# A change to a kernel

A Trainium2 kernel in raw Bass. Each change is traced through the code before it is run; then its result is given, and at the end why.

## The inputs

From the reference program:

~~~python
kernel_name = 'mk_decoder_preln_d1_seqx_r8_5c9738'
~~~

The reference program's inputs, by name, type and shape:

~~~text
x: float32 [4, 512, 128]
ctx_1024: float32 [4, 77, 128]
L0_attn_Wu: float32 [256, 128]
L0_attn_bu: float32 [256]
L0_attn_Wv: float32 [256, 128]
L0_attn_bv: float32 [256]
L0_attn_Wo: float32 [128, 256]
L0_attn_bo: float32 [128]
L0_attn_zero: float32 [8, 1]
L0_attn_pos: float32 [8, 255]
L0_xattn_Wq: float32 [128, 16, 64]
L0_xattn_Wk: float32 [128, 16, 64]
L0_xattn_Wv: float32 [128, 16, 64]
L0_xattn_Wo: float32 [16, 64, 128]
L0_xattn_proj: float32 [128, 64]
L0_ffn_router_w: float32 [8, 128]
L0_ffn_w_gate: float32 [8, 256, 128]
L0_ffn_w_up: float32 [8, 256, 128]
L0_ffn_w_down: float32 [8, 128, 256]
~~~

## The kernel

This version passes the check below. Parts that the changes do not touch are left out, as marked.

~~~python
import concourse.bass as bass
from concourse import mybir
from contextlib import ExitStack
F32 = mybir.dt.float32
F32R = mybir.dt.float32r
BF16 = mybir.dt.bfloat16
I32 = mybir.dt.int32
U32 = mybir.dt.uint32
ALU = mybir.AluOpType
ACT = mybir.ActivationFunctionType
AX = mybir.AxisListType
P = 128
NB = 4
POS = 512
# ... lines 15 to 19 left out
H, DH, M = 16, 64, 128
HA = P + 2
G = 4
NG = H // G
UNITS = H // 2
LAG = 3
E, HID = 8, 256
TOKENS = NB * POS
TOPK = 2
CAP = TOKENS
ROW = P + 2
PAD_ROW = E * CAP
BLOCKS = 40
RING = 8
EARLY = 2 * RING
LATE = BLOCKS - EARLY
EBITS = 3
LN_EPS = 1e-5
RMS_EPS = 1e-8
RELU_EPS = 1e-3
RATIO = float(M) ** -0.5
NO_DEST = TOPK * TOKENS
def decoder_kernel(nc, x, ctxT, wuv, bu, bv, woaT, bo, coef, wkv, wqo, projT, router, wgu, wd,
                   out, xs, ys):
    with ExitStack() as ctx:
        def sb(name, shape, dt=F32, stack=ctx):
            return stack.enter_context(nc.sbuf_tensor(name, shape, dt))
        def sem(name):
            return ctx.enter_context(nc.semaphore(name))
        X = sb("X", [P, TILES, P])
        y2T_hi = sb("y2T_hi", [P, NB, POS], F32R)
        y2T_lo = sb("y2T_lo", [P, NB, POS], F32R)
        feat_hi = sb("feat_hi", [P, H * M], F32R)
        feat_lo = sb("feat_lo", [P, H * M], F32R)
        kvw_sb = sb("kvw_sb", [P, NB, H * HA])
        router_sb = sb("router_sb", [P, E])
        outT = sb("outT", [P, POS])
        y2 = sb("y2", [P, TPB, P])
        ident = sb("ident", [P, P])
        stats = sb("stats", [P, TILES, 6])
        moments = sb("moments", [P, TILES, 2])
        moments_b = sb("moments_b", [P, TPB, 2])
        rstd = sb("rstd", [P, TPB])
        l_max = sb("l_max", [P, TPB])
        var_eps = sb("var_eps", [P, TPB])
        p_mhalf = sb("p_mhalf", [P, TILES])
        iota_e = sb("iota_e", [P, E])
        tri = sb("tri", [P, E, E])
        before = sb("before", [P, P], BF16)
        ones_bf = sb("ones_bf", [P, P], BF16)
        dest = sb("dest", [P, NB, TOPK, TPB], I32)
        seq = sb("seq", [1, LATE])
        pad_row = sb("pad_row", [P, ROW])
        base = sb("base", [P, E])
        table = sb("table", [1, BLOCKS], I32)
        word_of = sb("word_of", [1, BLOCKS // RING], I32)
        shifts = sb("shifts", [1, BLOCKS // RING, RING])
        with ExitStack() as first:
            def sa(name, shape, dt=F32):
                return sb(name, shape, dt, first)
            woa_hi = sa("woa_hi", [P, 2, P], F32R)
            woa_lo = sa("woa_lo", [P, 2, P], F32R)
            bias_o = sa("bias_o", [P, 1])
            acc = sa("acc", [P, 2, 2, POS])
            wuv_sb = acc[:, 1, 0, :]
            o_hi = sa("o_hi", [P, 2, POS], F32R)
            o_lo = sa("o_lo", [P, 2, POS], F32R)
            projT_sb = sa("projT_sb", [DH, M])
            wkv_sb = sa("wkv_sb", [P, H, P])
            wqo_sb = sa("wqo_sb", [P, H, P])
            wvo_hi = sa("wvo_hi", [P, H * P], F32R)
            wvo_lo = sa("wvo_lo", [P, H * P], F32R)
            ctxT_sb = sa("ctxT_sb", [P, NB * CTX])
            ctxT_hi = sa("ctxT_hi", [P, NB * CTX], F32R)
            ctxT_lo = sa("ctxT_lo", [P, NB * CTX], F32R)
            kp = sa("kp", [CTX, 2, G * M])
            vw = sa("vw", [CTX, 2, G, HA])
            wuv_hi = sa("wuv_hi", [P, 2 * D1], F32R)
            wuv_lo = sa("wuv_lo", [P, 2 * D1], F32R)
            woa_sb = sa("woa_sb", [P, 2, P])
            bias_v = sa("bias_v", [P, 2])
            bias_u = sa("bias_u", [P, 2])
            coef_sb = sa("coef_sb", [P, 2, NB])
            xn = sa("xn", [P, TPB, P])
            xnT_hi = sa("xnT_hi", [P, POS], F32R)
            xnT_lo = sa("xnT_lo", [P, POS], F32R)
            v_hist = sa("v_hist", [P, NB, 2, POS])
            u_sb = sa("u_sb", [P, 2, POS])
            ln1 = sa("ln1", [P, 9, TILES])
# ... lines 109 to 118 stand in the diff
        l_exp = sb("l_exp", [P, TPB, E])
        l_sum = sb("l_sum", [P, TPB])
        prob = sb("prob", [P, TPB, E])
        top_v = sb("top_v", [P, TPB, 8])
        top_i = sb("top_i", [P, TPB, 8], U32)
        top_f = sb("top_f", [P, TPB, TOPK])
        chosen = sb("chosen", [P, TPB, TOPK, E])
        taken = sb("taken", [P, TPB, E], BF16)
        w_sum = sb("w_sum", [P, TPB])
        slot_e = sb("slot_e", [P, TPB, E])
        slot_k = sb("slot_k", [P, TPB, TOPK, E])
        slot_f = sb("slot_f", [P, TPB, TOPK])
        slot_i = sb("slot_i", [P, TPB, TOPK], I32)
        t_cnt = sb("t_cnt", [1, E], I32)
        t_nb = sb("t_nb", [1, E])
        t_prod = sb("t_prod", [1, E, E])
        t_end = sb("t_end", [1, E])
        t_start = sb("t_start", [1, E])
        t_val = sb("t_val", [1, E])
        t_ge = sb("t_ge", [1, 2, LATE, E])
        t_oh = sb("t_oh", [1, LATE, E])
        t_mul = sb("t_mul", [1, 2, LATE, E])
        t_sum = sb("t_sum", [1, 3, LATE])
        t_tmp = sb("t_tmp", [1, E])
        t_used = sb("t_used", [1, E])
        with ExitStack() as second:
            def sc(name, shape, dt=F32):
                return sb(name, shape, dt, second)
# ... lines 147 to 162 stand in the diff
        num = ctx.enter_context(nc.psum_tensor("num", [P, TPB, POS], F32))
        bank += [num[:, i, :] for i in range(4)]
        bank += [ctx.enter_context(nc.psum_tensor(f"bank{i}", [P, POS], F32)) for i in (6, 7)]
        bank = [b if i in (2, 3, 4, 5) else b[:, :] for i, b in enumerate(bank)]
        uv_bank, kv_bank, ks_bank, o_bank, t_bank = bank[0:2], bank[2:4], bank[4:6], bank[6], bank[7]
        fold_bank = uv_bank + ks_bank
        z_bank = bank[0:2]
# ... lines 170 to 177 stand in the diff
        stats_done = sem("stats_done")
        moments_done = sem("moments_done")
        ln1_step = sem("ln1_step")
        ctx_hi_done, ctx_lo_done = sem("ctx_hi_done"), sem("ctx_lo_done")
        wuv_hi_done, wuv_lo_done = sem("wuv_hi_done"), sem("wuv_lo_done")
        wk_full, wk_hi_done, wk_lo_done = sem("wk_full"), sem("wk_hi_done"), sem("wk_lo_done")
        wvo_full, wvo_hi_done, wvo_lo_done = sem("wvo_full"), sem("wvo_hi_done"), sem("wvo_lo_done")
        wq_full, wq_hi_done, wq_lo_done = sem("wq_full"), sem("wq_hi_done"), sem("wq_lo_done")
        woa_split = sem("woa_split")
        xn_done, shortcut_done = sem("xn_done"), sem("shortcut_done")
        xnT_hi_done = sem("xnT_hi_done")
        uv_full, uv_evac = sem("uv_full"), sem("uv_evac")
        kp_full, kp_done, vw_full, vw_done = sem("kp_full"), sem("kp_done"), sem("vw_full"), sem("vw_done")
        ks_full, ks_free = sem("ks_full"), sem("ks_free")
        t_full, t_free = sem("t_full"), sem("t_free")
        conv_step, o_prod, o_hi_done, o_lo_done = sem("conv_step"), sem("o_prod"), sem("o_hi_done"), sem("o_lo_done")
        o_full, outT_done = sem("o_full"), sem("outT_done")
        ln2_stats, ln2_moments, ln2_step, y2_done, y2T_hi_done = map(sem, ("ln2_stats", "ln2_moments", "ln2_step", "y2_done", "y2T_hi_done"))
        z_full, relu_done, q_done = map(sem, ("z_full", "relu_done", "q_done"))
        num_done, rden_done, att_done = sem("num_done"), sem("rden_done"), sem("att_done")
        tb_full = sem("tb_full")
        ln3_stats, ln3_moments, ln3_step, y3_done, y3T_done, y3_twice = map(
            sem, ("ln3_stats", "ln3_moments", "ln3_step", "y3_done", "y3T_done", "y3_twice"))
# ... lines 201 to 212 stand in the diff
        add_step = sem("add_step")
        stored = sem("stored")
        block = ctx.enter_context(nc.Block())
        def t_job(kind, n):
            order = [("xn", 0)]
            for m in range(1, NB):
                order += [("xn", m), ("out", m - 1), ("y2", m - 1)]
            order += [("out", NB - 1), ("y2", NB - 1)]
            return order.index((kind, n))
        def split_matmul(ps, a_hi, a_lo, b_hi, b_lo, start=True, stop=True):
            nc.tensor.matmul(ps, a_hi, b_hi, start=start, stop=False)
            nc.tensor.matmul(ps, a_hi, b_lo, start=False, stop=False)
            return nc.tensor.matmul(ps, a_lo, b_hi, start=False, stop=stop)
        def batch(t, n):
            return t[:, n, :] if isinstance(n, int) else t[:, bass.ds(n, 1), :].rearrange("p a c -> p (a c)")
        def tile_of(n, t):
            return X[:, TPB * n + t, :] if isinstance(n, int) else \
                X[:, bass.ds(n * TPB + t, 1), :].rearrange("p a c -> p (a c)")
        xs_blocks = xs.rearrange("(a p) c -> p a c", p=P)
        x_view = x.rearrange("n (t p) d -> n p t d", p=P)
        out_view = out.rearrange("n (t p) d -> n p t d", p=P)
        ys_view = ys.rearrange("(k n t p) d -> k n p t d", k=TOPK, n=NB, p=P)
# ... lines 235 to 242 stand in the diff
        DVE_ROUTE = (3, 4, 5, 5, 6, 6, 7, 7, 9, 9)
        ACT_Y3 = 6
        ACT_EXP = 8
        PE_Y3, PE_LOGITS, PE_RANKS = 6, 7, 12
        ROUTE_STEPS = 24
        TAKEN_STEP = 16
        FILLS = 3 * 16
        ROWS_EARLY, WORDS_EARLY, ROWS_LATE, WORDS_LATE = 21, 24, 50, 53
        LN1_STEPS = 10
        gu_bank, tx_bank, th_bank, dn_bank = bank[0:2], bank[2], bank[3:5], bank[5]
        def wait_past(eng, semaphore, value):
            if not isinstance(value, int) or value > 0:
                eng.wait_ge(semaphore, value)
        def over_batches(eng, body, end):
            body(0, None)
            with eng.Fori(1, NB - 1) as n:
                body(n, n - 1)
            body(NB - 1, NB - 2)
            end()
        def wait_alone(eng, semaphore, value):
            eng.wait_ge(semaphore, value)
            if not isinstance(value, int):
                eng.sem_inc(waits_passed, 1)
        def pipeline(eng, stages, window=None, beside=None, late=None):
            depth = max(lag for lag, _ in stages)
            def tick(i, j):
                for lag, fn in stages:
                    s = i * RING + (j - lag)
                    if not isinstance(s, int) or 0 <= s < BLOCKS:
                        fn(s, (j - lag) % RING, i + (j - lag) // RING, *((j - lag,) if window else ()))
            for i in range(EARLY // RING):
                if window:
                    window(i)
                for j in range(RING):
                    tick(i, j)
                    for step in (beside or {}).get(i * RING + j, ()):
                        step()
            if late:
                late()
            with eng.Fori(EARLY // RING, BLOCKS // RING) as i:
                if window:
                    window(i)
                for j in range(RING):
                    tick(i, j)
            if window:
                window(BLOCKS // RING)
            for j in range(depth):
                tick(BLOCKS // RING, j)
        @block.sync
        def _(sp):
            sp.dma_start(projT_sb[:, :], projT).then_inc(ld_proj, 16)
            for g in range(NG):
                sp.dma_start(wkv_sb[:, G * g:G * (g + 1), :], wkv[:, G * g:G * (g + 1), :]).then_inc(ld_wkv[g], 16)
            sp.dma_start(ctxT_sb[:, :], ctxT).then_inc(ld_ctx, 16)
            sp.dma_start(wqo_sb[:, :, :], wqo).then_inc(ld_wqo, 16)
            sp.dma_start(wuv_sb, wuv).then_inc(ld_wuv, 16)
            for dst, src in ((bias_v[:, :], bv), (bias_u[:, :], bu), (bias_o[:, :], bo), (coef_sb[:, :, :], coef)):
                sp.dma_start(dst, src).then_inc(ld_small, 16)
            sp.dma_start(router_sb[:, :], router).then_inc(ld_small, 16)
            sp.dma_start(woa_sb[:, :, :], woaT).then_inc(ld_woa, 16)
            sp.wait_ge(consts, CONSTS)
            for a in range(0, FILL_ROWS, 43):
                sp.dma_start(xs_blocks[:, a:a + 43, :],
                             pad_row[:, :].unsqueeze(1).broadcast_to([P, 43, ROW])).then_inc(filled, 16)
# ... lines 307 to 317 stand in the diff
            def load_block(s, j, reused):
                row = sp.value_load(table[0:1, bass.ds(s, 1)], min_val=0, max_val=PAD_ROW)
                if reused:
                    sp.wait_ge(tx_full, s - RING + 1)
                    sp.wait_ge(meta_done, s - RING + 1)
                sp.dma_start(xb[:, j, :], xs[bass.ds(row, P), :]).then_inc(ld_xb[j], 16)
            for j in range(RING):
                load_block(j, j, False)
            for s in range(RING, EARLY):
                load_block(s, s % RING, True)
            sp.wait_ge(table_step, ROWS_LATE)
            sp.wait_ge(sent, 16 * TOPK * TPB * NB)
            with sp.Fori(EARLY // RING, BLOCKS // RING) as i:
                for j in range(RING):
                    load_block(i * RING + j, j, True)
            for j in range(RING):
                sp.wait_ge(y_sent[j], 16 * BLOCKS // RING)
            for n in range(NB):
                for k in range(TOPK):
                    sp.dma_start(y_back[:, k, n, :].rearrange("p (t c) -> p t c", t=TPB),
                                 ys_view[k, n, :, :, :]).then_inc(ld_y[n], 16)
            for n in range(NB):
                sp.wait_ge(add_step, 2 * (n + 1))
                sp.dma_start(out_view[n, :, :, :], X[:, TPB * n:TPB * (n + 1), :]).then_inc(stored, 16)
            sp.wait_ge(stored, 16 * NB)
        @block.gpsimd
        def _(pool):
# ... lines 345 to 398 left out
            def split(dst_hi, dst_lo, src, done, count):
                g.tensor_copy(dst_hi, src).then_inc(done, 1)
                pool.wait_ge(done, count + 1)
                g.tensor_tensor(dst_lo, src, dst_hi, ALU.subtract).then_inc(done, 1)
            pool.wait_ge(ld_woa, 16)
# ... lines 404 to 411 left out
            for n in range(NB):
# ... lines 413 to 419 left out
                if n + 1 < NB:
                    pool.wait_ge(t_full, t_job("xn", n) + 1)
                    for t in range(TPB * (n + 1), TPB * (n + 2)):
                        g.tensor_scalar(xn[:, t % TPB, :], X[:, t, :], moments[:, t, 0:1], ln1[:, SCALE, t:t + 1],
                                        ALU.subtract, ALU.mult).then_inc(xn_done, 1)
                if n:
                    ln2(n - 1)
                    pool.wait_ge(ln2_step, 2 * n)
                    for t in range(TPB):
                        g.tensor_scalar(y2[:, t, :], X[:, TPB * (n - 1) + t, :], moments_b[:, t, 0:1], rstd[:, t:t + 1],
                                        ALU.subtract, ALU.mult).then_inc(y2_done, 1)
                pool.wait_ge(o_hi_done, n + 1)
                g.tensor_tensor(o_lo[:, :, :], acc[:, n % 2, :, :], o_hi[:, :, :], ALU.subtract).then_inc(o_lo_done, 1)
# ... lines 433 to 442 left out
            def batch4(t, m):
                return t[:, m:m + 1, :, :] if isinstance(m, int) else t[:, bass.ds(m, 1), :, :]
            def scatter(m, t):
# ... lines 446 to 450 left out
                for k in range(TOPK):
                    g.indirect_dma_start(
                        out=xs, out_offset=bass.IndirectOffsetOnAxis(ap=slot_i[:, t, k:k + 1], axis=0),
                        in_=rows[:, k, t, :], in_offset=None).then_inc(sent, 16)
            def attention(n, m):
                for k in range(H):
                    if m is None and k == POOL_LN2:
                        ln2(NB - 1)
                    if m is not None and k == POOL_NORM:
                        third_norm(m)
                    for t in range(TPB):
                        if m is not None and k == SCATTER[t]:
# ... lines 463 to 466 left out
            def take_meta(s, j, turn):
                wait_alone(pool, ld_xb[j], turn * 16 + 16)
                if not isinstance(s, int) or s >= RING:
                    wait_alone(pool, y_sent[j], turn * 16)
                g.tensor_copy(meta[:, j, :], xb[:, j, P:P + 2].bitcast(I32)).then_inc(meta_done, 1)
            def send(s, j, turn):
                wait_alone(pool, yo_done, s + 1)
                g.indirect_dma_start(
                    out=ys, out_offset=bass.IndirectOffsetOnAxis(ap=meta[:, j, 0:1], axis=0),
                    in_=yo[:, j, :], in_offset=None, bounds_check=NO_DEST - 1, oob_is_err=False).then_inc(y_sent[j], 16)
            pipeline(pool, [(0, take_meta), (3, send)],
                     beside={6 + t: [lambda t=t: scatter(NB - 1, t)] for t in range(TPB)})
        @block.scalar
        def _(act):
# ... lines 481 to 484 left out
            def copy(dst, src, **kw):
                return a.activation(dst, src, ACT.Copy, **kw)
            for g in range(NG):
                act.wait_ge(wk_full, g + 1)
                copy(feat_hi[:, POS * g:POS * (g + 1)], fold_bank[g], scale=RATIO).then_inc(wk_hi_done, 1)
            act.wait_ge(ld_ctx, 16)
            copy(ctxT_hi[:, :], ctxT_sb[:, :]).then_inc(ctx_hi_done, 1)
            for g in range(NG):
                act.wait_ge(wvo_full, g + 1)
                copy(wvo_hi[:, POS * g:POS * (g + 1)], fold_bank[g]).then_inc(wvo_hi_done, 1)
            act.wait_ge(ld_wuv, 16)
            copy(wuv_hi[:, :], wuv_sb).then_inc(wuv_hi_done, 1)
            act.wait_ge(ld_small, 16 * 5)
            act.wait_ge(consts, CONSTS)
            def y2T_high(n):
                act.wait_ge(t_full, t_job("y2", n) + 1)
                copy(y2T_hi[:, n, :], t_bank).then_inc(y2T_hi_done, 1)
            def mixer_output(n):
# ... lines 503 to 505 left out
                a.activation(outT[:, :], o_bank, ACT.Identity, bias=bias_o[:, 0:1]).then_inc(outT_done, 1)
            def wq_high(g):
                act.wait_ge(wq_full, g + 1)
                copy(feat_hi[:, POS * g:POS * (g + 1)], uv_bank[g % 2], scale=RATIO).then_inc(wq_hi_done, 1)
            for n in range(NB):
                def values(i):
# ... lines 512 to 515 left out
                    copy(vw[:, i % 2, :, 0:P], kv_bank[1][0:CTX, :].rearrange("p (h d) -> p h d", h=G)).then_inc(vw_done, 1)
                def keep_kvw(u):
                    act.wait_ge(ks_full, UNITS * n + u + 1)
                    copy(kvw_sb[:, n, 2 * HA * u:2 * HA * (u + 1)], ks_bank[u % 2][:, 0:2 * HA]).then_inc(ks_free, 1)
# ... lines 520 to 523 left out
                copy(xnT_hi[:, :], t_bank).then_inc(xnT_hi_done, 1)
# ... lines 525 to 547 left out
                    y2T_high(n - 1)
                act.wait_ge(o_prod, n + 1)
                if n:
                    act.wait_ge(o_full, n)
                copy(o_hi[:, :, :], acc[:, n % 2, :, :]).then_inc(o_hi_done, 1)
            wq_high(2)
            wq_high(3)
            a.preload_act_table(ACT.Exp)
            act.wait_ge(ks_free, UNITS * NB)
            act.wait_ge(wq_lo_done, NG)
            def turned_rows(m):
                act.wait_ge(tb_full, m + 1)
                copy(y3T[:, :], t_bank).then_inc(y3T_done, 1)
            def second_rows(m):
                act.wait_ge(y3_done, m * TPB + TPB)
                copy(rows[:, 1, :, 0:P], rows[:, 0, :, 0:P]).then_inc(y3_twice, 1)
            def exponentials(m):
                act.wait_ge(route, m * ROUTE_STEPS + 3)
                a.activation(l_exp[:, :, :], l_sub[:, :, :], ACT.Exp).then_inc(exp_done, 1)
            def attention(n, m):
                for k in range(H):
                    f = n * H + k
                    act.wait_ge(z_full, f + 1)
                    wait_past(act, q_done, f - 1)
                    a.activation(relu_z[:, k % 2, :], z_bank[k % 2], ACT.Relu).then_inc(relu_done, 1)
# ... lines 573 to 583 stand in the diff
                        y2T_high(NB - 1)
                    if m is not None and k == ACT_Y3:
                        turned_rows(m)
                        second_rows(m)
                    if m is not None and k == ACT_EXP:
# ... lines 589 to 609 stand in the diff
        @block.vector
        def _(dve):
            v = nc.vector
            def lo(dst, src, hi, scale=1.0, op=ALU.mult):
                return v.scalar_tensor_tensor(dst, src, scale, hi, op, ALU.subtract)
            def first_moments(n):
                dve.wait_ge(ld_x[n], 16)
                for t in range(TPB * n, TPB * (n + 1)):
                    v.bn_stats(stats[:, t, :], X[:, t, :]).then_inc(stats_done, 1)
                dve.wait_ge(stats_done, TPB * (n + 1))
                for t in range(TPB * n, TPB * (n + 1)):
                    v.bn_aggr(moments[:, t, :], stats[:, t, :]).then_inc(moments_done, 1)
            def wk_low(g):
                dve.wait_ge(wk_hi_done, g + 1)
                part = slice(POS * g, POS * (g + 1))
                lo(feat_lo[:, part], fold_bank[g], feat_hi[:, part], RATIO).then_inc(wk_lo_done, 1)
            def wvo_low(g):
                dve.wait_ge(wvo_hi_done, g + 1)
                part = slice(POS * g, POS * (g + 1))
                lo(wvo_lo[:, part], fold_bank[g], wvo_hi[:, part]).then_inc(wvo_lo_done, 1)
            first_moments(0)
            wk_low(0)
            wk_low(1)
            first_moments(1)
            wk_low(2)
            wk_low(3)
            dve.wait_ge(ctx_hi_done, 1)
            lo(ctxT_lo[:, :], ctxT_sb[:, :], ctxT_hi[:, :]).then_inc(ctx_lo_done, 1)
# ... lines 638 to 644 left out
            lo(wuv_lo[:, :], wuv_sb, wuv_hi[:, :]).then_inc(wuv_lo_done, 1)
            dve.wait_ge(ln1_step, LN1_STEPS + 2)
            for t in range(TPB):
                v.tensor_scalar(xn[:, t, :], X[:, t, :], moments[:, t, 0:1], ln1[:, SCALE, t:t + 1],
                                ALU.subtract, ALU.mult).then_inc(xn_done, 1)
# ... lines 650 to 653 left out
            def residual(n):
                dve.wait_ge(t_full, t_job("out", n) + 1)
                dve.wait_ge(shortcut_done, TPB * (n + 1))
                part = X[:, TPB * n:TPB * (n + 1), :].rearrange("p t c -> p (t c)")
                v.tensor_tensor(part, part, t_bank, ALU.add).then_inc(t_free, 1)
# ... lines 659 to 664 left out
            def second_norm(n):
                dve.wait_ge(ln2_step, 2 * (n + 1))
                for t in range(TPB):
                    v.tensor_scalar(y2[:, t, :], X[:, TPB * n + t, :], moments_b[:, t, 0:1], rstd[:, t:t + 1],
                                    ALU.subtract, ALU.mult).then_inc(y2_done, 1)
            def y2T_low(n):
                dve.wait_ge(y2T_hi_done, n + 1)
                lo(y2T_lo[:, n, :], t_bank, y2T_hi[:, n, :]).then_inc(t_free, 1)
            def wq_low(g):
                dve.wait_ge(wq_hi_done, g + 1)
                part = slice(POS * g, POS * (g + 1))
                lo(feat_lo[:, part], uv_bank[g % 2], feat_hi[:, part], RATIO).then_inc(wq_lo_done, 1)
            for n in range(NB):
# ... lines 678 to 693 left out
                lo(xnT_lo[:, :], t_bank, xnT_hi[:, :]).then_inc(t_free, 1)
# ... lines 695 to 731 left out
            def blocks_table(first, count):
# ... lines 733 to 742 left out
                if not early:
                    tstep(lambda: v.tensor_tensor(t_nb[o, :], t_nb[o, :], t_used[o, :], ALU.subtract))
                tstep(lambda: v.tensor_tensor(t_prod[o, :, :], tri[o, :, :], t_nb[o, :].unsqueeze(1).broadcast_to([1, E, E]), ALU.mult))
                tstep(lambda: v.tensor_reduce(t_end[o, :], t_prod[o, :, :], AX.X, ALU.add))
                tstep(lambda: v.tensor_tensor(t_start[o, :], t_end[o, :], t_nb[o, :], ALU.subtract))
                if not early:
                    tstep(lambda: v.tensor_tensor(t_tmp[o, :], t_start[o, :], t_used[o, :], ALU.subtract))
# ... lines 750 to 757 left out
                tstep(lambda: v.tensor_tensor(oh, ge[:, 0, :, :], ge[:, 1, :, :], ALU.subtract))
# ... lines 759 to 773 left out
                if early:
                    tstep(lambda: v.tensor_scalar(t_tmp[o, :], t_end[o, :], float(EARLY), None, ALU.min))
                    tstep(lambda: v.tensor_scalar(t_nb[o, :], t_start[o, :], float(EARLY), None, ALU.min), False)
                    tstep(lambda: v.tensor_tensor(t_used[o, :], t_tmp[o, :], t_nb[o, :], ALU.subtract))
# ... lines 778 to 795 left out
            def third_norm(m):
                dve.wait_ge(ln3_step, m * 2 + 2)
                for t in range(TPB):
                    v.tensor_scalar(rows[:, 0, t, 0:P], tile_of(m, t), moments_b[:, t, 0:1], rstd[:, t:t + 1],
                                    ALU.subtract, ALU.mult).then_inc(y3_done, 1)
            def routing(m):
# ... lines 802 to 808 left out
                def softmax_start():
                    dve.wait_ge(logits_full, m + 1)
                    step(lambda: v.tensor_reduce(l_max[:, :], logits, AX.X, ALU.max), False)
                    step(lambda: v.tensor_tensor(l_sub[:, :, :], logits, over(l_max[:, :], 2, e3), ALU.subtract))
# ... lines 813 to 829 left out
                    step(lambda: v.tensor_tensor(taken[:, :, :], chosen[:, :, 0, :], chosen[:, :, 1, :], ALU.add))
                    step(lambda: v.tensor_tensor(w_sum[:, :], top_v[:, :, 0], top_v[:, :, 1], ALU.add), False)
                def weights():
                    step(lambda: v.reciprocal(w_sum[:, :], w_sum[:, :]))
                    step(lambda: v.tensor_tensor(rows[:, :, :, P + 1].rearrange("p k t -> p t k"), top_v[:, :, 0:TOPK],
                                                 over(w_sum[:, :], 2, kk), ALU.mult))
                def slots():
                    dve.wait_ge(rank_full, m + 1)
                    step(lambda: v.tensor_tensor(slot_e[:, :, :], rank, over(base[:, :], 1, e3), ALU.add), False)
                    step(lambda: v.tensor_tensor(slot_k[:, :, :, :], chosen[:, :, :, :], over(slot_e[:, :, :], 2, ke), ALU.mult))
                def places():
                    step(lambda: v.tensor_reduce(slot_f[:, :, :], slot_k[:, :, :, :], AX.X, ALU.add))
                    step(lambda: v.tensor_tensor(base[:, :], base[:, :], total, ALU.add), False)
                    step(lambda: v.tensor_copy(slot_i[:, :, :], slot_f[:, :, :]))
                    assert count[0] == ROUTE_STEPS, count[0]
                return [softmax_start, softmax_sum, softmax_end, top, top_index, choose, take, weights, slots, places]
            def attention(n, m):
                if m is not None:
                    third_moments(m)
                    steps = list(zip(DVE_ROUTE, routing(m), strict=True))
                for k in range(H):
                    if m is None and k == 0:
                        residual(NB - 1)
                    weighted_sum(n, k)
                    if m is None and k == 0:
# ... lines 855 to 865 stand in the diff
                        for at, step in steps:
                            if at == k:
                                step()
                        if isinstance(n, int) and k >= H - 6:
                            i = 5 * (k - (H - 6))
                            table_steps(0, EARLY, i, i + 5)
# ... lines 872 to 888 stand in the diff
                dve.wait_ge(ld_y[n], 16 * TOPK)
                part = X[:, TPB * n:TPB * (n + 1), :].rearrange("p t c -> p (t c)")
                for k in range(TOPK):
                    v.tensor_tensor(part, part, y_back[:, k, n, :], ALU.add).then_inc(add_step, 1)
                    if k == 0:
                        dve.wait_ge(add_step, 2 * n + 1)
        @block.tensor
        def _(pe):
            def transposes(dst, srcs):
                for i, src in enumerate(srcs):
                    last = nc.tensor.transpose(dst[:, P * i:P * (i + 1)], src, ident[:, :])
                return last
            pe.wait_ge(ld_proj, 16)
            def project(ps, w, g):
                for h in range(G * g, G * (g + 1)):
                    last = nc.tensor.matmul(ps[:, M * (h % G):M * (h % G + 1)], w[0:DH, h, :], projT_sb[:, :],
                                            start=True, stop=True)
                return last
            for g in range(NG):
                pe.wait_ge(ld_wkv[g], 16)
                project(fold_bank[g], wkv_sb, g).then_inc(wk_full, 1)
            pe.wait_ge(ld_wqo, 16)
            for g in range(NG):
                pe.wait_ge(wk_lo_done, g + 1)
                for h in range(G * g, G * (g + 1)):
                    last = nc.tensor.matmul(fold_bank[g][:, P * (h % G):P * (h % G + 1)], wkv_sb[DH:P, h, :],
                                            wqo_sb[DH:P, h, :], start=True, stop=True)
                last.then_inc(wvo_full, 1)
            def turn(kind, n):
                if t_job(kind, n):
                    pe.wait_ge(t_free, t_job(kind, n))
            def out_back(n):
                pe.wait_ge(outT_done, n + 1)
                turn("out", n)
                transposes(t_bank, [outT[:, P * t:P * (t + 1)] for t in range(TPB)]).then_inc(t_full, 1)
            def mixer_out(n):
# ... lines 925 to 929 left out
                for j in range(2):
                    last = split_matmul(o_bank, woa_hi[:, j, :], woa_lo[:, j, :], o_hi[:, j, :], o_lo[:, j, :],
                                        start=j == 0, stop=j == 1)
                last.then_inc(o_full, 1)
            def y2_back(n):
                pe.wait_ge(y2_done, TPB * (n + 1))
                turn("y2", n)
                transposes(t_bank, [y2[:, t, :] for t in range(TPB)]).then_inc(t_full, 1)
            for n in range(NB):
                c_hi, c_lo = (c[:, CTX * n:CTX * (n + 1)] for c in (ctxT_hi, ctxT_lo))
                def context(i):
                    f = NG * n + i
                    part = slice(POS * i, POS * (i + 1))
# ... lines 943 to 946 left out
                    split_matmul(kv_bank[0][0:CTX, :], c_hi, c_lo, feat_hi[:, part], feat_lo[:, part]).then_inc(kp_full, 1)
# ... lines 948 to 951 left out
                    split_matmul(kv_bank[1][0:CTX, :], c_hi, c_lo, wvo_hi[:, part], wvo_lo[:, part]).then_inc(vw_full, 1)
                def kvw(u):
# ... lines 954 to 958 left out
                    for i in range(2):
                        h = 2 * (u % 2) + i
                        last = nc.tensor.matmul(ks_bank[u % 2][:, HA * i:HA * (i + 1)], kp[:, (u // 2) % 2, M * h:M * (h + 1)],
                                                vw[:, (u // 2) % 2, h, :], start=True, stop=True)
                    last.then_inc(ks_full, 1)
# ... lines 964 to 969 left out
                turn("xn", n)
# ... lines 971 to 975 left out
                for i in range(4):
# ... lines 977 to 979 left out
                    split_matmul(uv_bank[i % 2], wuv_hi[:, w], wuv_lo[:, w], xnT_hi[:, :], xnT_lo[:, :]).then_inc(uv_full, 1)
# ... lines 981 to 1003 left out
            def features(n, h):
                wait_past(pe, relu_done, n * H + h - 1)
                part = slice(M * h, M * (h + 1))
                split_matmul(z_bank[h % 2], feat_hi[:, part], feat_lo[:, part], batch(y2T_hi, n), batch(y2T_lo, n)
                             ).then_inc(z_full, 1)
            def numerators(n, h):
# ... lines 1010 to 1012 left out
                for t in range(TPB):
                    part = slice(P * t, P * (t + 1))
                    if t % 2 == 0:
                        wait_past(pe, att_done, (f - 2) * TPB + t + 2)
                    nc.tensor.matmul(num[:, 2 * (h % 2) + t // 2, HA * (t % 2):HA * (t % 2 + 1)], q[:, h % 4, part], kvw_h,
# ... lines 1018 to 1021 left out
            def router_logits(m):
                pe.wait_ge(y3T_done, m + 1)
                pe.wait_ge(route, m * ROUTE_STEPS + 1)
                for t in range(TPB):
                    last = nc.tensor.matmul(o_bank[:, E * t:E * (t + 1)], y3T[:, P * t:P * (t + 1)], router_sb[:, :],
                                            start=t == 0, stop=t == TPB - 1, skip_group_check=True)
                last.then_inc(logits_full, 1)
            def ranks(m):
# ... lines 1030 to 1032 left out
                for t in range(TPB):
# ... lines 1034 to 1037 left out
                    last = nc.tensor.matmul(o_bank[:, 128:128 + E], ones_bf[:, :], taken[:, t, :],
                                            start=False, stop=t == TPB - 1, skip_group_check=True)
                last.then_inc(rank_full, 1)
            def attention(n, m):
                for k in range(H):
                    features(n, k)
                    if k >= LAG:
                        numerators(n, k - LAG)
                    elif m is not None:
                        numerators(m, k - LAG + H)
                    if m is None:
                        if k == PE_MIXER:
                            mixer_out(NB - 1)
                        if k == PE_OUT:
                            out_back(NB - 1)
                        if k == PE_Y2:
                            y2_back(NB - 1)
                        if k == H - 1:
                            pe.wait_ge(t_free, 3 * NB)
                    else:
                        if k == PE_Y3:
                            turn_rows(m)
                        if k == PE_LOGITS:
                            router_logits(m)
                        if k == PE_RANKS:
                            ranks(m)
            def last_routing():
                for h in range(H - LAG, H):
                    numerators(NB - 1, h)
# ... lines 1067 to 1099 stand in the diff
                words[:] = [pe.value_load(word_of[0:1, bass.ds(w, 1)]) if not isinstance(w, int) or 0 <= w < BLOCKS // RING
                            else None for w in (i - 1, i)]
            def expert(offset):
                word = words[0] if offset < 0 else words[1]
                return ((word >> (EBITS * (offset % RING))) & (E - 1)).with_bounds(min_val=0, max_val=E - 1)
            def batch_r(t, e):
                return t[:, bass.ds(e, 1), :].rearrange("p a c -> p (a c)")
            pipeline(pe, [(0, turn_x), (1, gate_up), (2, turn_h), (3, down)], load_experts, beside={
                1: [lambda: turn_rows(NB - 1), lambda: router_logits(NB - 1)], 5: [lambda: ranks(NB - 1)]},
                late=lambda: pe.wait_ge(table_step, WORDS_LATE))
def kernel(**inputs):
    import numpy as np
    import concourse.bacc as bacc
    from concourse.bass_utils import run_bass_kernel_spmd
    w = {k.replace("L0_", ""): np.asarray(v) for k, v in inputs.items()}
    coef = np.concatenate([w["attn_zero"], w["attn_pos"][:, :NB - 1]], axis=1)
    arrays = {
        "x": w["x"],
        "ctxT": w["ctx_1024"].transpose(2, 0, 1).reshape(P, NB * CTX),
        "wuv": np.concatenate([w["attn_Wu"].T, w["attn_Wv"].T], axis=1),
        "bu": w["attn_bu"].reshape(2, P).T,
        "bv": w["attn_bv"].reshape(2, P).T,
        "woaT": w["attn_Wo"].T.reshape(2, P, P).transpose(1, 0, 2),
        "bo": w["attn_bo"].reshape(P, 1),
# ... lines 1124 to 1128 left out
        "wgu": np.concatenate([w["ffn_w_gate"].transpose(2, 0, 1), w["ffn_w_up"].transpose(2, 0, 1)], axis=2),
        "wd": w["ffn_w_down"].transpose(2, 0, 1).reshape(2, P, E, P).transpose(1, 2, 0, 3).reshape(P, E, HID),
# ... lines 1131 to 1142 left out
~~~

## The check

Each version is built for the chip and then run in the instruction-level simulator with its race detector on. The run must end, and the outputs must be finite and agree with the reference within bounds. A version can fail by a data race, a semaphore race, a deadlock, NaN or inf, wrong values, a read of memory that it has not written, or a refusal by the build. The simulator fills memory that was never written with NaN and refuses most reads of bytes that still belong to an earlier tile.

## Change 1, to the kernel above

~~~diff
--- before.py
+++ after.py
@@ -109,10 +109,8 @@
             p_half = sa("p_half", [P, TILES])
             p_mone = sa("p_mone", [P, TILES])
         V_EPS, RSTD, STD, RMS, INV, SCALE, ONE_RSTD, NEG_SHIFT, SHIFT = range(9)
-        wgu_hi = sb("wgu_hi", [P, E, 2 * HID], F32R)
-        wgu_lo = sb("wgu_lo", [P, E, 2 * HID], F32R)
-        wd_hi = sb("wd_hi", [P, E, HID], F32R)
-        wd_lo = sb("wd_lo", [P, E, HID], F32R)
+        wgu_sb = sb("wgu_sb", [P, E, 2 * HID])
+        wd_sb = sb("wd_sb", [P, E, HID])
         rows = sb("rows", [P, TOPK, TPB, ROW])
         y3T = sb("y3T", [P, POS])
         l_sub = sb("l_sub", [P, TPB, E])
@@ -147,16 +145,12 @@
             relu_z = sc("relu_z", [P, 2, POS])
             q = sc("q", [P, 4, POS])
             rden = sc("rden", [P, 2, TPB])
-            wgu_raw = sc("wgu_raw", [P, 2, 2 * HID])
-            wd_raw = sc("wd_raw", [P, 2, HID])
         xb = sb("xb", [P, RING, ROW])
         meta = sb("meta", [P, RING, 2], I32)
-        xT_hi = sb("xT_hi", [P, 2, P], F32R)
-        xT_lo = sb("xT_lo", [P, 2, P], F32R)
+        xT = sb("xT", [P, 2, P])
         silu_g = sb("silu_g", [P, 2, HID])
         hid = sb("hid", [P, 2, HID])
-        hT_hi = sb("hT_hi", [P, 2, HID], F32R)
-        hT_lo = sb("hT_lo", [P, 2, HID], F32R)
+        hT = sb("hT", [P, 2, HID])
         yo = sb("yo", [P, RING, P])
         y_back = sb("y_back", [P, TOPK, NB, POS])
         bank = [ctx.enter_context(nc.psum_tensor(f"bank{i}", [P, POS], F32)) for i in range(2)]
@@ -170,8 +164,7 @@
         ld_x = [sem(f"ld_x{n}") for n in range(NB)]
         ld_proj, ld_wqo, ld_ctx, ld_wuv = map(sem, ("ld_proj", "ld_wqo", "ld_ctx", "ld_wuv"))
         ld_wkv = [sem(f"ld_wkv{g}") for g in range(NG)]
-        ld_small, ld_woa = map(sem, ("ld_small", "ld_woa"))
-        ld_moe = [sem("ld_moe_even"), sem("ld_moe_odd")]
+        ld_small, ld_woa, ld_wgu, ld_wd = map(sem, ("ld_small", "ld_woa", "ld_wgu", "ld_wd"))
         filled = sem("filled")
         waits_passed = sem("waits_passed")
         consts = sem("consts")
@@ -201,12 +194,11 @@
         logits_full, exp_done, rank_full = sem("logits_full"), sem("exp_done"), sem("rank_full")
         route = sem("route")
         dest_done, sent = sem("dest_done"), sem("sent")
-        moe_hi_done, moe_split = sem("moe_hi_done"), sem("moe_split")
         table_step = sem("table_step")
         ld_xb = [sem(f"ld_xb{j}") for j in range(RING)]
-        meta_done, tx_full, xT_hi_done, xT_lo_done = map(sem, ("meta_done", "tx_full", "xT_hi_done", "xT_lo_done"))
+        meta_done, tx_full, xT_done = map(sem, ("meta_done", "tx_full", "xT_done"))
         gu_full, silu_done, hid_done = sem("gu_full"), sem("silu_done"), sem("hid_done")
-        th_full, hT_hi_done, hT_lo_done = sem("th_full"), sem("hT_hi_done"), sem("hT_lo_done")
+        th_full, hT_done = sem("th_full"), sem("hT_done")
         dn_full, yo_done = sem("dn_full"), sem("yo_done")
         y_sent = [sem(f"y_sent{j}") for j in range(RING)]
         ld_y = [sem(f"ld_y{n}") for n in range(NB)]
@@ -235,8 +227,6 @@
         FILL_ROWS = xs_blocks.shape[1]
         CONSTS = 16 + RING
         PE_MIXER, PE_OUT, PE_Y2, ACT_Y2, DVE_Y2, POOL_LN2 = 1, 2, 6, 6, 3, 2
-        SPLIT = (3, 4, 6, 7, 9, 10, 12, 13)
-        DVE_SPLIT = tuple(k - 2 for k in SPLIT)
         POOL_NORM = 3
         SCATTER = (13, 13, 14, 15)
         DVE_NORM = 1
@@ -307,11 +297,9 @@
             sp.wait_ge(wq_lo_done, NG)
             sp.wait_ge(o_full, NB)
             sp.wait_ge(ks_free, UNITS * NB)
-            for e in range(E):
-                if e >= 2:
-                    sp.wait_ge(moe_split, 2 * (e - 1))
-                sp.dma_start(wgu_raw[:, e % 2, :], wgu[:, e, :]).then_inc(ld_moe[e % 2], 16)
-                sp.dma_start(wd_raw[:, e % 2, :], wd[:, e, :]).then_inc(ld_moe[e % 2], 16)
+            sp.dma_start(wd_sb[:, :, :], wd).then_inc(ld_wd, 16)
+            for e in range(0, E, 2):
+                sp.dma_start(wgu_sb[:, e:e + 2, :], wgu[:, e:e + 2, :]).then_inc(ld_wgu, 16)
             sp.wait_ge(table_step, ROWS_EARLY)
             sp.wait_ge(sent, 16 * TOPK * TPB * (NB - 1))
             sp.wait_ge(num_done, NB * H * TPB)
@@ -573,11 +561,6 @@
                     wait_past(act, num_done, (f - 3) * TPB)
                     act.wait_ge(relu_done, f + 1)
                     copy(q[:, k % 4, :], relu_z[:, k % 2, :], bias=RELU_EPS).then_inc(q_done, 1)
-                    if m is None and k in SPLIT:
-                        e = SPLIT.index(k)
-                        act.wait_ge(ld_moe[e % 2], 32 * (e // 2 + 1))
-                        copy(wgu_hi[:, e, :], wgu_raw[:, e % 2, :]).then_inc(moe_hi_done, 1)
-                        copy(wd_hi[:, e, :], wd_raw[:, e % 2, :]).then_inc(moe_hi_done, 1)
                     if m is None and k == PE_MIXER:
                         mixer_output(NB - 1)
                     if m is None and k == ACT_Y2:
@@ -589,21 +572,18 @@
                         exponentials(m)
             over_batches(act, attention, lambda: None)
             a.preload_act_table(ACT.Silu)
-            def x_high(s, j, turn):
+            def keep_xT(s, j, turn):
                 act.wait_ge(tx_full, s + 1)
-                copy(xT_hi[:, j % 2, :], tx_bank[:, 0:P]).then_inc(xT_hi_done, 1)
+                copy(xT[:, j % 2, :], tx_bank[:, 0:P]).then_inc(xT_done, 1)
             def gate(s, j, turn):
                 act.wait_ge(gu_full, s + 1)
                 a.activation(silu_g[:, j % 2, :], gu_bank[j % 2][:, 0:HID], ACT.Silu).then_inc(silu_done, 1)
-            def h_high(s, j, turn):
-                act.wait_ge(th_full, s + 1)
-                copy(hT_hi[:, j % 2, :], th_bank[j % 2][:, 0:HID]).then_inc(hT_hi_done, 1)
             def weigh(s, j, turn):
                 act.wait_ge(dn_full, s + 1)
                 act.wait_ge(meta_done, s + 1)
                 a.activation(yo[:, j, :], dn_bank[:, 0:P], ACT.Copy,
                              scale=meta[:, j, 1:2].bitcast(F32)).then_inc(yo_done, 1)
-            pipeline(act, [(0, x_high), (1, gate), (2, h_high), (3, weigh)], beside={
+            pipeline(act, [(0, keep_xT), (1, gate), (3, weigh)], beside={
                 1: [lambda: turned_rows(NB - 1), lambda: second_rows(NB - 1)],
                 2: [lambda: a.preload_act_table(ACT.Exp), lambda: exponentials(NB - 1),
                     lambda: a.preload_act_table(ACT.Silu)]})
@@ -855,11 +835,6 @@
                         second_norm(NB - 1)
                     if m is None and k == DVE_Y2:
                         y2T_low(NB - 1)
-                    if m is None and k in DVE_SPLIT:
-                        e = DVE_SPLIT.index(k)
-                        dve.wait_ge(moe_hi_done, 2 * e + 2)
-                        v.tensor_tensor(wgu_lo[:, e, :], wgu_raw[:, e % 2, :], wgu_hi[:, e, :], ALU.subtract).then_inc(moe_split, 1)
-                        v.tensor_tensor(wd_lo[:, e, :], wd_raw[:, e % 2, :], wd_hi[:, e, :], ALU.subtract).then_inc(moe_split, 1)
                     if m is not None:
                         if k == DVE_NORM:
                             third_norm(m)
@@ -872,17 +847,14 @@
             def last_routing():
                 third_moments(NB - 1)
             over_batches(dve, attention, last_routing)
-            def x_low(s, j, turn):
-                dve.wait_ge(xT_hi_done, s + 1)
-                lo(xT_lo[:, j % 2, :], tx_bank[:, 0:P], xT_hi[:, j % 2, :]).then_inc(xT_lo_done, 1)
+            def keep_hT(s, j, turn):
+                dve.wait_ge(th_full, s + 1)
+                v.tensor_copy(hT[:, j % 2, :], th_bank[j % 2][:, 0:HID]).then_inc(hT_done, 1)
             def hidden(s, j, turn):
                 dve.wait_ge(silu_done, s + 1)
                 v.tensor_tensor(hid[:, j % 2, :], gu_bank[j % 2][:, HID:2 * HID], silu_g[:, j % 2, :], ALU.mult).then_inc(hid_done, 1)
-            def h_low(s, j, turn):
-                dve.wait_ge(hT_hi_done, s + 1)
-                lo(hT_lo[:, j % 2, :], th_bank[j % 2][:, 0:HID], hT_hi[:, j % 2, :]).then_inc(hT_lo_done, 1)
             part = routing(NB - 1)
-            pipeline(dve, [(0, x_low), (1, hidden), (2, h_low)], beside={
+            pipeline(dve, [(1, hidden), (2, keep_hT)], beside={
                 0: [lambda: third_norm(NB - 1)], 2: part[0:1], 3: part[1:4], 4: part[4:8], 6: part[8:10],
                 **{7 + i: [lambda i=i: table_steps(EARLY, LATE, 8 * i, 8 * i + 8)] for i in range(4)}})
             for n in range(NB):
@@ -1067,33 +1039,32 @@
             over_batches(pe, attention, last_routing)
             pe.wait_ge(table_step, WORDS_EARLY)
             pe.wait_ge(att_done, NB * H * TPB)
-            pe.wait_ge(moe_split, 2 * E)
+            pe.wait_ge(ld_wgu, 16 * E // 2)
+            pe.wait_ge(ld_wd, 16)
             def turn_x(s, j, turn, offset):
                 pe.wait_ge(ld_xb[j], turn * 16 + 16)
-                wait_past(pe, xT_lo_done, s)
+                wait_past(pe, xT_done, s)
                 nc.tensor.transpose(tx_bank[:, 0:P], xb[:, j, 0:P], ident[:, :]).then_inc(tx_full, 1)
             def gate_up(s, j, turn, offset):
                 e = expert(offset)
-                pe.wait_ge(xT_lo_done, s + 1)
+                pe.wait_ge(xT_done, s + 1)
                 if not isinstance(s, int) or s >= 2:
                     pe.wait_ge(hid_done, s - 1)
-                split_matmul(gu_bank[j % 2], xT_hi[:, j % 2, :], xT_lo[:, j % 2, :], batch_r(wgu_hi, e), batch_r(wgu_lo, e)
-                             ).then_inc(gu_full, 1)
+                nc.tensor.matmul(gu_bank[j % 2], xT[:, j % 2, :], batch_r(wgu_sb, e), start=True, stop=True).then_inc(gu_full, 1)
             def turn_h(s, j, turn, offset):
                 pe.wait_ge(hid_done, s + 1)
                 if not isinstance(s, int) or s >= 2:
-                    pe.wait_ge(hT_lo_done, s - 1)
+                    pe.wait_ge(hT_done, s - 1)
                 transposes(th_bank[j % 2], [hid[:, j % 2, P * c:P * (c + 1)] for c in range(2)]).then_inc(th_full, 1)
             def down(s, j, turn, offset):
                 e = expert(offset)
-                pe.wait_ge(hT_lo_done, s + 1)
+                pe.wait_ge(hT_done, s + 1)
                 wait_past(pe, yo_done, s)
                 for c in range(2):
                     part = slice(P * c, P * (c + 1))
-                    last = split_matmul(dn_bank[:, 0:P], hT_hi[:, j % 2, part], hT_lo[:, j % 2, part],
-                                        wd_hi[:, bass.ds(e, 1), part].rearrange("p a c -> p (a c)"),
-                                        wd_lo[:, bass.ds(e, 1), part].rearrange("p a c -> p (a c)"),
-                                        start=c == 0, stop=c == 1)
+                    last = nc.tensor.matmul(dn_bank[:, 0:P], hT[:, j % 2, part],
+                                            wd_sb[:, bass.ds(e, 1), part].rearrange("p a c -> p (a c)"),
+                                            start=c == 0, stop=c == 1)
                 last.then_inc(dn_full, 1)
             words = []
             def load_experts(i):
~~~

### Trace

**Step 1. Hunks in order.**
- 109: `wgu_hi/lo`, `wd_hi/lo` become `wgu_sb`, `wd_sb`.
- 147: `wgu_raw`, `wd_raw` leave `second`; the `xT` and `hT` pairs become single F32 buffers.
- 170, 201: `ld_wgu`, `ld_wd`, `xT_done`, `hT_done` replace `ld_moe`, the split semaphores and the hi/lo pairs.
- 235: `SPLIT`, `DVE_SPLIT` go.
- 307: SP loads the expert weights straight into `wd_sb` and `wgu_sb`.
- 573, 855: the ACT and DVE splits go.
- 589, 872: ACT keeps `xT`, DVE keeps `hT`.
- 1067: PE waits on the loads and runs single fp32 matmuls.

**Step 2. The new layout.** `first` closes before `wgu_sb` is allocated, so later tensors reuse its space. Bytes per partition from the start of `first`:
- `woa_hi` 0–1024, `woa_lo` 1024–2048, `bias_o` 2048–2052.
- `acc` 8192 bytes to about 10244, `o_hi` to 14340, `o_lo` to 18436, `projT_sb` to 18948.
- `wkv_sb` to 27140, `wqo_sb` to 35332, `wvo_hi` to 43524, `wvo_lo` to 51716.

Over these, `wgu_sb` takes 8*512*4 = 16384 bytes, 0–16384. `wd_sb` takes 8*256*4 = 8192, 16384–24576. `rows` (4160 bytes) and `y3T` follow, to about 30784. The small routing and table tensors end near 37K, then come `relu_z` (4096) and `q` (8192), over `wvo_hi` and `wvo_lo`. The footprint shrinks, so space is no concern.

**Step 3. Do `relu_z` and `q`, now lower, land on live data?** `wvo_hi` and `wvo_lo` are read by the `vw_full` matmuls. Their results pass through `vw` into `ks_bank`, and ACT runs `act.wait_ge(ks_free, UNITS * NB)` before any attention write. That wait covers these readers.

**Step 4. Who writes the weight bytes, and when?** In the old code the first SP writes went to `wgu_raw` and `wd_raw`, inside `second`, above 48 KiB of split weights. Bytes 0–16384 were written by ACT through `copy(wgu_hi[:, e, :], ...)`. Expert 0 was written at k = 3 and expert 1, bytes 2048–4096, at k = 4. Both follow `mixer_output(NB - 1)` at k = `PE_MIXER` = 1 on ACT's own queue, with ACT's `act.wait_ge(relu_done, f + 1)` of a later k between.

Now SP writes them by DMA. Its waits are `wq_lo_done` 4, `o_full` 4 and `ks_free` 32. It then issues `wd_sb`, then `wgu_sb[:, 0:2, :]`, which covers bytes 0–4096.

**Step 5. Which readers of bytes 0–24576 does `o_full` cover?** `woa_hi`, `woa_lo`, `o_hi`, `o_lo` are operands of the `split_matmul` calls in `mixer_out`; `last.then_inc(o_full, 1)` sits on the last, and matmuls complete in order on PE, as the Trainium skill states. `acc` is read for `o_hi` and `o_lo`, which precede those matmuls. `projT_sb`, `wkv_sb` and `wqo_sb` feed earlier PE work. All of these are finished when `o_full` reaches 4.

**Step 6. Is `bias_o` covered?** Its reader is `a.activation(outT[:, :], o_bank, ACT.Identity, bias=bias_o[:, 0:1]).then_inc(outT_done, 1)`. The value in `o_bank` exists only after the very matmul that raises `o_full`. For n = 3 this runs in attention batch 0 at k = 1. At that trip:
- PE finishes `mixer_out(3)` and `o_full` becomes 4.
- SP, with its other two waits met earlier, is released and issues the `wd` and `wgu` DMAs.
- ACT, released by the same event, reads `bias_o` at bytes 2048–2052.

SP has no wait on `outT_done`, nor on any later value that follows it. The old `moe_split` waits are gone, and they only held the raw slots anyway. Lines 503 to 505 are left out, but a wait placed there holds ACT; it cannot delay SP. A wait by ACT on `ld_wgu` would be needed to order the pair the other way, and reading the bias after being overwritten would give wrong values.

The read and the DMA write into expert 1's first word therefore stay unordered. Issuing `wd` first gives no order either: the skill says DMA queues order nothing against a compute engine except through semaphores. Small padding between tensors would not move `bias_o` out of a 16 KiB range.

**Step 7. Does the load meet its consumer?** PE waits `ld_wgu` 16*8//2 = 64, the total of four DMAs, and `ld_wd` 16. Full totals are sound even though the four share a semaphore.

**Step 8. Block pipeline, `xT`.** `turn_x(s)` waits `xT_done` s, so `tx_bank` has been copied out. `keep_xT(s)` writes slot s%2 after `tx_full` s+1; `gate_up(s-2)` ran a tick before `turn_x(s)` on PE, so its read is over. For s = 0, `wait_past` skips; for s = 39 the tail ticks serve the rest.

**Step 9. `hT`.** `turn_h(s)` waits `hT_done` s-1, so `th_bank[s%2]` from block s-2 is free. `keep_hT(s)` waits `th_full` s+1, and `down(s-2)` was issued one tick before `turn_h(s)`. DVE's stages at lags 1 and 2 keep depth 2; ACT keeps depth 3 through `weigh`. No cycle appears: `hidden` needs `silu_done`, `keep_hT` needs only PE.

**Step 10. Overlays after `second`.** `xb` lies on `relu_z` and 64 bytes of `q`; SP waits `num_done` at NB*H*TPB first. `xT`, `silu_g`, `hid` and `hT` lie on `q`; their writers follow PE work issued after `att_done` at its total. `yo` covers `rden`, whose use also precedes `att_done`.

**Step 11. Operands.** Both matmul operands are plain F32 from SBUF, the outputs are F32 in PSUM with at most 512 columns, and DVE's PSUM copy writes SBUF. Nothing here is illegal.

**Step 12. Weighing.** One fault stands: the direct load of `wgu_sb` over `bias_o` while ACT's last mixer output still reads it. Both are released by `o_full` = 4 and no semaphore links them, on every schedule. The forecast is a data race in SBUF, reported before wrong values would matter.

Verdict before the run: it fails with a data race (chance of passing: 11 in 100).

### Result

The version failed with a data race.

~~~text
RaceCondition: Single-core race (core 0)
WRITE(wgu_sb) without proper synchronization with prior op READ(bias_o) which is Activation instruction #101, but this WRITE is only synchronized with Activation instructions through #96. The current op is SDMA packets on HWDGE queue of SP (qSPDynamicHW) engines 0,1,2,3,4,5,6,7,8,9,10,11,12,13,14,15 (#18 on engine 0).
Prior Instruction I-1279 : ACT Activation wait:S[t_full]>=9 out=[dt.float32@outT_set:[[512, 128], [1, 512]]] in=[dt.float32@bank6_set:[[512, 128], [1, 512]], dt.float32@bias_o_set:[[1, 128], [1, 1]], 1, 0] func=ActivationFunctionType.Identity  update:S[outT_done]++1
Current Instruction I-74 :  SP DMACopy out=[dt.float32@wgu_sb_set:[[4096, 128], [1, 1024]]] in=[dt.float32@in_wgu_set:[[4096, 128], [1, 1024]]] queue=qSPDynamicHW mode=Copy oob_is_err=True cce_op=AluOpType.bypass single_packet=False ant_dge_precooked=True  update:S[ld_wgu]+=16
~~~

## Trying a fix

Step 6 found this fault. The message's `READ(bias_o)`, Activation instruction #101 with `update:S[outT_done]++1`, is its last mixer output; `WRITE(wgu_sb)`, I-74, is SP's first `wgu_sb` load, ordered only through #96. SP needs `outT_done` at NB before that load; moving `bias_o` would alter the layout instead.

~~~diff
--- before.py
+++ after.py
@@ -297,4 +297,5 @@
             sp.wait_ge(wq_lo_done, NG)
             sp.wait_ge(o_full, NB)
+            sp.wait_ge(outT_done, NB)
             sp.wait_ge(ks_free, UNITS * NB)
             sp.dma_start(wd_sb[:, :, :], wd).then_inc(ld_wd, 16)
~~~

The activation that reads `bias_o` raises `outT_done` once per batch, so NB means the fourth read is over before SP issues any expert load. That activation needs no expert weight, so no cycle forms. PE already waits on the same rising counter, and no space changes. The remaining risk is a hidden overlap of the lowered routing tensors with an early reader in a left-out line; the printed waits appear to cover these. Chance of passing: 86 in 100.

The patched version passed the check.

The pass confirms that a wait on `outT_done` at NB removes the reported race and hides no second fault that the check finds; the patched version was not run on a chip. The calls of `mixer_output` for the first three batches stand in left-out lines; the run, which ended, bears out that `outT_done` reaches NB. The patch cures the fault and keeps the direct loads. Placed before both, it also holds back the `wd_sb` load, which does not touch `bias_o`; a wait just before the `wgu_sb` loop would likely serve, but was not run.

## Why change 1 failed

The deciding rule is that memory reused from a closed scope is free only after the last access to every tensor that lay there in the bytes reused. `o_full` marks the end of the matmul, and the bias is read after it. Before the change ACT wrote these bytes itself, after that read and behind its own later `act.wait_ge(relu_done, f + 1)`, which covers it. The Trainium skill calls unsynced concurrent access to the same memory a real hazard, so a chip could add weights as the bias; not run.

The trace in hindsight. The forecast was right. Step 6 decided it: it placed `bias_o` under the new weights and saw that its read comes after `o_full`. Its release of ACT by `o_full` rests on left-out lines; the missing order stands either way. Its claim that a wait there could not delay SP is borne out by the race report. Step 10 leans on `num_done` and `att_done` increments that are not printed.

To carry over. When a DMA replaces an engine's own writes into memory reused from a closed scope, list every earlier tensor in those bytes, small biases included, and check that the DMA's waits order it after each one's last access, not merely after the matmul whose result is used together with that tensor.
